# A change to a kernel

A Trainium2 kernel in raw Bass. Each change is traced through the code before it is run; then its result is given, and at the end why.

## The inputs

From the reference program:

~~~python
kernel_name = 'mk_adaln_ffn_d4_seqx_r8_ef7d70'
~~~

The reference program's inputs, by name, type and shape:

~~~text
x: float32 [4, 256, 256]
fside_BxSxS_0: float32 [4, 256, 256]
cond_512: float32 [4, 64]
L0_cond_w: float32 [256]
L0_cond_u: float32 [256]
L0_ffn_router_w: float32 [16, 256]
L0_ffn_w_gate: float32 [16, 256, 176]
L0_ffn_w_up: float32 [16, 256, 176]
L0_ffn_w_down: float32 [16, 176, 256]
L0_ffn_sh_gate: float32 [256, 704]
L0_ffn_sh_up: float32 [256, 704]
L0_ffn_sh_down: float32 [704, 256]
L0_ffn_sh_gate_w: float32 [256, 1]
L1_cond_w: float32 [256]
L1_cond_u: float32 [256]
L1_ffn_W_gate: float32 [16, 256]
L1_ffn_W_qkv: float32 [768, 256]
L2_cond_w: float32 [256]
L2_cond_u: float32 [256]
L2_ffn_weight: bfloat16 [256, 256]
L2_ffn_bias: bfloat16 [256]
L3_cond_w: float32 [256]
L3_cond_u: float32 [256]
L3_ffn_wg: float32 [256, 8]
L3_ffn_w1: float32 [8, 128, 256]
L3_ffn_w2: float32 [8, 256, 128]
~~~

## The kernel

This version passes the check below. Parts that the changes do not touch are left out, as marked.

~~~python
from contextlib import ExitStack
import numpy as np
import concourse.bass as bass
from concourse import mybir
from concourse.alu_op_type import AluOpType as ALU
F32 = mybir.dt.float32
F32R = mybir.dt.float32r
BF16 = mybir.dt.bfloat16
FP8 = mybir.dt.float8e4
ACT = mybir.ActivationFunctionType
AX = mybir.AxisListType
P = 128
LAYERS = 4
B, T, C, TE = 4, 256, 256, 64
N = B * T
CH = C // P
COLS = CH * N
HB = CH * B
PAIR = 2 * T
PAIRS = HB // 2
PAIR_ORDER = (0, 2, 1, 3)
Q4 = 512
TILES = N // P
E0, I_MOE, I_SH, K0 = 16, 176, 704, 4
GATES = E0 + 1
ROWS0 = E0 * I_MOE + I_SH
CHUNKS = -(-ROWS0 // (2 * P)) * 2
WCOLS = 2 * CH * P + C
RAWCOLS = WCOLS + P
# ... lines 30 to 35 stand in the diff
VGAP = 3 * HD
VW = 3 * VGAP + 2 * HD
GROUPS = 6
PCOLS = GROUPS * Q4
BLOCKS = 2 * B
CAP = 30.0
LOW = -3.0e38
def at_least(eng, sem, value):
    if isinstance(value, int) and value <= 0:
        return
    eng.wait_ge(sem, value)
def build(nc, a, out):
    ctx = ExitStack()
    with ctx:
        def sb(name, shape, dt=F32):
            return ctx.enter_context(nc.sbuf_tensor(name, shape, dt))
        def sem(name):
            return ctx.enter_context(nc.semaphore(name))
        bank = [ctx.enter_context(nc.psum_tensor(f"bank{i}", [P, Q4], F32)) for i in range(8)]
        x = sb("x", [P, COLS])
        f = sb("f", [P, COLS])
        mix = sb("mix", [P, LAYERS * COLS])
        sig = sb("sig", [P, 2, Q4])
# ... lines 59 to 85 left out
        identb = sb("identb", [P, P], BF16)
# ... lines 87 to 129 left out
        qs = sb1("qs", [P, HEADS // 2, N], F32R)
        negmask = sb1("negmask", [P, P], BF16)
# ... lines 132 to 135 left out
        keys_t = sb1("keys_t", [P, N], F32R)
        nmax = sb1("nmax", [P, 2, 2, HEADS // 2])
        nmx = sb1("nmx", [P, 2, 2, 2, HEADS // 2], F32R)
        nmx_t = sb1("nmx_t", [2 * HEADS, 2, P])
        pexp = [sb1(f"pexp{i}", [P, PCOLS]) for i in range(2)]
        rden = sb1("rden", [P // 2, Q4])
        yt = sb1("yt", [P, 2, T])
        own1.close()
        own2 = ExitStack()
        def sb2(name, shape, dt=F32):
            return own2.enter_context(nc.sbuf_tensor(name, shape, dt))
        xq = sb2("xq", [P, COLS], FP8)
        y2a = sb2("y2a", [P, 2, Q4], BF16)
        y2b = sb2("y2b", [P, 2, Q4], BF16)
        w3a_hi = sb2("w3a_hi", [P, CH, E3 * H3], F32R)
        w3a_lo = sb2("w3a_lo", [P, CH, E3 * H3], F32R)
        w3b_hi = sb2("w3b_hi", [P, E3, C], F32R)
# ... lines 153 to 161 stand in the diff
        w3b_raw = mix[:, 0:COLS].rearrange("p (e n) -> p e n", e=E3)
        ctx.enter_context(nc.allow_low_precision(reason="exact splits into float32r parts"))
        d_f = [sem("d_f0"), sem("d_f1")]
# ... lines 165 to 182 left out
        v_dscan = sem("v_dscan")
        v_nscan = sem("v_nscan")
        v_guard = sem("v_guard")
        v_den = sem("v_den")
        v_mix = sem("v_mix")
        c_sig = sem("c_sig")
        v_s = sem("v_s")
        c_shi = sem("c_shi")
        v_slo = sem("v_slo")
        p_slo = sem("p_slo")
        t_rout = sem("t_rout")
        v_r = sem("v_r")
        c_r = sem("c_r")
# ... lines 196 to 208 left out
        v_x = sem("v_x")
# ... lines 210 to 214 left out
        p_const = sem("p_const")
        d_spread = sem("d_spread")
        d_sel3 = sem("d_sel3")
        t_qc = sem("t_qc")
        c_qc = sem("c_qc")
# ... lines 220 to 226 stand in the diff
        v_red = sem("v_red")
        v_k1 = sem("v_k1")
        v_kst = sem("v_kst")
        v_val = sem("v_val")
        t_kt = sem("t_kt")
        c_kt = sem("c_kt")
        t_a = sem("t_a")
        v_nmax = sem("v_nmax")
        v_nmx = sem("v_nmx")
        t_nmx = sem("t_nmx")
# ... lines 237 to 241 left out
        t_pv = sem("t_pv")
        v_rden = sem("v_rden")
        v_y = sem("v_y")
# ... lines 245 to 256 left out
        v_h3 = sem("v_h3")
        c_h3 = sem("c_h3")
        v_h3lo = sem("v_h3lo")
        t_d3 = sem("t_d3")
# ... lines 261 to 282 left out
        def guard_den(v, st, part):
            cut = slice(part * T, (part + 1) * T)
            v.tensor_scalar(out=df[:, st, cut], in0=df[:, st, cut], scalar1=1e-8, scalar2=None,
                            op0=ALU.max).then_inc(v_guard, 1)
        def invert_den(v, st, part, quarter, k):
            cut = slice(part * T + quarter * P, part * T + (quarter + 1) * P)
            v.wait_ge(v_guard, 2 * k + part + 1)
            v.reciprocal(df[:, st, cut], df[:, st, cut]).then_inc(v_den, 1)
        def finish_mix(v, l, p, st, num):
            for j in range(2):
                cut = slice(j * T, (j + 1) * T)
# ... lines 294 to 296 left out
        def pool_dkv(g, l, p, st):
            g.tensor_tensor(out=dkv[:, st, :], in0=mixed(l, p * PAIR, PAIR), in1=f[:, p * PAIR:(p + 1) * PAIR],
                            op=ALU.mult).then_inc(p_dkv, 1)
        def pool_sums(g, l, p, st, k):
            g.wait_ge(v_dscan, 4 * (k + 1))
            g.tensor_tensor(out=df[:, st, :], in0=df[:, st, :], in1=db[:, st, :], op=ALU.add).then_inc(p_dsum, 1)
            g.wait_ge(c_ek, 2)
            g.wait_ge(p_dsum, k + 1)
            g.tensor_tensor(out=df[:, st, :], in0=df[:, st, :], in1=mixed(l, p * PAIR, PAIR), op=ALU.add).then_inc(p_den, 1)
            g.wait_ge(v_nscan, 4 * (k + 1))
            g.tensor_tensor(out=nf[:, st, :], in0=nf[:, st, :], in1=nb[:, st, :], op=ALU.add).then_inc(p_nsum, 1)
            g.wait_ge(p_nsum, k - PAIRS + 1)
            g.tensor_tensor(out=nf[:, st, :], in0=nf[:, st, :], in1=dkv[:, st, :], op=ALU.add).then_inc(p_num, 1)
        def chunk(i):
            return slice(PAIR_ORDER[i] * Q4, (PAIR_ORDER[i] + 1) * Q4)
        def of_batch(buf, b, layer=0):
            return buf[:, layer * COLS:(layer + 1) * COLS].rearrange("p (h n) -> p h n", h=CH)[:, :, b * T:(b + 1) * T]
        def halves(buf):
            return buf.rearrange("p (h n) -> p h n", h=CH)
        def sigmoid_of(c, l, i):
            c.wait_ge(v_x, (i + 1) if l == 1 else 4 + TILES + i + 1)
            c.wait_ge(v_s, 4 * l + i - 1)
            c.activation(sig[:, i % 2, :], x[:, chunk(i)], ACT.Sigmoid).then_inc(c_sig, 1)
        def high_of(c, l, i):
            c.wait_ge(v_s, 4 * l + i + 1)
            c.activation(s_hi[:, chunk(i)], s[:, chunk(i)], ACT.Copy).then_inc(c_shi, 1)
        R0 = 33
        R3 = R0 + 9
        ALIST = [[(r, m, nm) for m in range(0, 8, nm) for r in range(2)] for nm in (4, 2)]
# ... lines 326 to 331 stand in the diff
            w = T if kc == 0 else P
            at = (0 if kc == 0 else 8 * T) + (r * 4 + m) * w
            return buf[k % 2][:, at:at + nm * w]
        def cond_dve(v, l, add):
            add(0)
            add(1)
            for i in range(5):
                if i < 4:
                    v.wait_ge(c_sig, 4 * l + i + 1)
                    v.wait_ge(v_mix, 8 * l + 8)
                    if l == 3:
                        v.wait_ge(v_xq, 4)
                    v.tensor_tensor(out=s[:, chunk(i)], in0=sig[:, i % 2, :],
                                    in1=mix[:, l * COLS + chunk(i).start:l * COLS + chunk(i).stop], op=ALU.mult).then_inc(v_s, 1)
                if i < 2:
                    add(i + 2)
                if i >= 1:
                    v.wait_ge(c_shi, (4 if l == 1 else 8) + i)
                    v.tensor_tensor(out=s_lo[:, chunk(i - 1)], in0=s[:, chunk(i - 1)], in1=s_hi[:, chunk(i - 1)].bitcast(F32),
                                    op=ALU.subtract).then_inc(v_slo, 1)
        @block.sync
        def _(sp):
            sp.dma_start(temb[:, :, :], a["temb"].rearrange("(o b) t -> o b t", o=1).to_broadcast([P, B, TE])).then_inc(d_small, 16)
            sp.dma_start(wcol[:, :, :], a["w"]).then_inc(d_small, 16)
            sp.dma_start(ucol[:, :, :], a["u"]).then_inc(d_small, 16)
            for h in range(CH):
                sp.dma_start(f[:, h * N:(h + 1) * N], a["fT"][h * P:(h + 1) * P, :]).then_inc(d_f[h], 16)
# ... lines 359 to 387 left out
        def _(c):
# ... lines 389 to 393 left out
            for h in range(CH):
                cut = slice(h * N, (h + 1) * N)
                c.wait_ge(v_cap, 2 * h + 1)
                c.activation(ek[:, cut], ek[:, cut], ACT.Exp).then_inc(c_ek, 1)
                c.wait_ge(v_cap, 2 * h + 2)
                c.activation(mix[:, cut], mix[:, cut], ACT.Exp).then_inc(c_euk, 1)
            c.wait_ge(d_in, 32)
            for p in PAIR_ORDER:
                cut = slice(p * PAIR, (p + 1) * PAIR)
                c.activation(s[:, cut], x[:, cut], ACT.Sigmoid).then_inc(c_sig, 1)
            for k, p in enumerate(PAIR_ORDER):
                cut = slice(p * PAIR, (p + 1) * PAIR)
                c.wait_ge(v_s, k + 1)
# ... lines 407 to 419 stand in the diff
                    if last and n == 1:
                        c.wait_ge(d_w1, 32)
                        c.activation(wq_hi[:, :, :], w1raw[:, :, 0:C], ACT.Copy).then_inc(c_w1, 1)
                        c.activation(wkv_hi[:, :, :], w1raw[:, :, C:3 * C], ACT.Copy).then_inc(c_w1, 1)
                    c.wait_ge(t_g, 4 * i + n + 1)
                    at_least(c, v_up, 4 * i + n - 1)
                    c.activation(sil[:, hf, :], bank[4][:, :], ACT.Silu).then_inc(c_sil, 1)
                    if first and n == 0:
                        for j in range(2):
                            c.wait_ge(t_rtr, j + 1)
                            c.activation(gate_t[:, j * Q4:(j + 1) * Q4], bank[7 - j][0:2 * GATES, :], ACT.Copy).then_inc(c_gate, 1)
                    if hf == 0 and not (last and ch == 1):
                        at_least(c, t_down, 4 * i + 2 * ch)
                        c.wait_ge(d_raw[1 - ch], 16 * (i + 1 + ch))
                        c.activation(whi[1 - ch][:, :], raw[:, 1 - ch, :], ACT.Copy).then_inc(c_whi, 1)
# ... lines 435 to 446 left out
            for n in range(4):
# ... lines 448 to 451 left out
                c.activation(qc_hi[:, n % 2, (n // 2) * Q4:(n // 2 + 1) * Q4], bank[5 + n % 2][:, :], ACT.Copy).then_inc(c_qc, 1)
            def key_copy(t):
                c.wait_ge(t_kt, t + 1)
                c.activation(keys_t[:, t * P:(t + 1) * P], bank[6 + t % 2][:, 0:P], ACT.Copy).then_inc(c_kt, 1)
            for t in range(TILES + 3):
                if t < TILES:
                    c.wait_ge(t_kv, t + 1)
                    at_least(c, v_red, t - 1)
# ... lines 460 to 467 stand in the diff
                c.wait_ge(t_nmx, t + 1)
                at_least(c, d_nmx[t % 2], 32 * (t // 2))
                c.activation(nmx_t[:, t % 2, :], bank[6][0:2 * HEADS, 0:P], ACT.Copy).then_inc(c_nmx, 1)
            for t in range(AHEAD):
                maxima(t)
            for k in range(BLOCKS):
                for gi in range(GROUPS):
                    g = k * GROUPS + gi
                    c.wait_ge(t_b, g + 1)
                    kc, r, m, nm = BLIST[gi]
                    at_least(c, t_pv, k - 1)
                    c.activation(p_at(pexp, k, kc, r, m, nm), bank[2 + g % 2][:, :], ACT.Exp, scale=HD ** -0.5).then_inc(c_p, 1)
                    if gi == 1 and k >= 1 and k + AHEAD - 1 < TILES:
                        maxima(k + AHEAD - 1)
            for b in range(B):
                c.wait_ge(v_x, 4 + 2 * b + 2)
                c.wait_ge(v_s, 8 + b - 1)
                c.activation(halves(sig[:, b % 2, :]), of_batch(x, b), ACT.Sigmoid).then_inc(c_sig, 1)
            c.wait_ge(d_w3, 32)
            c.activation(w3a_hi[:, :, :], w3a_raw, ACT.Copy).then_inc(c_w3, 1)
            c.activation(w3b_hi[:, :, :], w3b_raw, ACT.Copy).then_inc(c_w3, 1)
            for i in range(6):
                if i < 4:
                    q = PAIR_ORDER[i]
                    c.wait_ge(t_l2, i + 1)
                    at_least(c, v_x, 4 + TILES + i - 1)
                    c.activation(y2a[:, i % 2, :], bank[q][:, :], ACT.Copy, scale=scale2[:, 0:1]).then_inc(c_y2, 1)
# ... lines 495 to 501 left out
            def hidden3(n):
                c.wait_ge(t_h3, n + 1)
# ... lines 504 to 510 stand in the diff
            for j in range(2):
                c.wait_ge(t_rtr, 2 + j + 1)
                c.activation(gate3_t[:, j * Q4:(j + 1) * Q4], bank[7 - j][0:2 * E3, :], ACT.Copy).then_inc(c_gate, 1)
            for n in range(2 * E3):
# ... lines 515 to 522 stand in the diff
            v.tensor_reduce(out=tsum[:, :], in_=temb[:, :, :], op=ALU.add, axis=AX.X).then_inc(v_tf, 1)
            v.memset(db[:, :, T - 1::T], 0.0).then_inc(v_zero, 1)
            v.memset(nb[:, :, T - 1::T], 0.0).then_inc(v_zero, 1)
            for h in range(CH):
                cut = slice(h * N, (h + 1) * N)
                v.wait_ge(d_f[h], 16)
                v.tensor_scalar(out=ek[:, cut], in0=f[:, cut], scalar1=CAP, scalar2=None, op0=ALU.min).then_inc(v_cap, 1)
                if h == 0:
                    v.wait_ge(d_small, 48)
                v.tensor_scalar(out=mix[:, cut], in0=f[:, cut], scalar1=ucol[:, 0, h:h + 1], scalar2=CAP,
                                op0=ALU.add, op1=ALU.min).then_inc(v_cap, 1)
            v.wait_ge(c_tf, 1)
            v.tensor_scalar(out=tdecay[:, :], in0=tf[:, :], scalar1=0.5, scalar2=0.5, op0=ALU.mult, op1=ALU.add).then_inc(v_tf, 1)
            for h in range(CH):
                v.tensor_scalar(out=tmul[:, h, :], in0=tf[:, :], scalar1=0.2, scalar2=0.8, op0=ALU.mult, op1=ALU.add).then_inc(v_tf, 1)
# ... lines 538 to 543 left out
            for k in range(PAIRS + 1):
# ... lines 545 to 552 left out
                if k >= 1:
# ... lines 554 to 560 left out
                    v.wait_ge(v_den, 4 * k)
                    v.wait_ge(t_num, k)
                    finish_mix(v, 0, p, (k - 1) % 2, bank[(k - 1) % 2])
                    cut = slice(p * PAIR, (p + 1) * PAIR)
                    v.wait_ge(v_mix, 2 * k)
                    v.wait_ge(c_sig, k)
                    v.tensor_tensor(out=s[:, cut], in0=s[:, cut], in1=mix[:, cut], op=ALU.mult).then_inc(v_s, 1)
            for l in range(1, LAYERS):
                for h in range(CH):
                    cut = slice(h * N, (h + 1) * N)
                    v.tensor_scalar(out=mix[:, l * COLS + h * N:l * COLS + (h + 1) * N], in0=f[:, cut],
                                    scalar1=ucol[:, l, h:h + 1], scalar2=CAP, op0=ALU.add, op1=ALU.min).then_inc(v_cap, 1)
            v.wait_ge(c_shi, PAIRS)
            v.tensor_tensor(out=s_lo[:, COLS - PAIR:COLS], in0=s[:, COLS - PAIR:COLS], in1=s_hi[:, COLS - PAIR:COLS].bitcast(F32),
                            op=ALU.subtract).then_inc(v_slo, 1)
            v.wait_ge(t_rout, 1)
            lg = bank[7][:, :].rearrange("p (t e) -> p t e", t=TILES)[:, :, 0:E0]
            v.tensor_reduce(out=rmax[:, :], in_=lg, op=ALU.max, axis=AX.X).then_inc(v_r, 1)
            v.wait_ge(v_r, 1)
            v.tensor_tensor(out=prob[:, :, 0:E0], in0=lg, in1=rmax[:, :].unsqueeze(2).to_broadcast([P, TILES, E0]),
                            op=ALU.subtract).then_inc(v_r, 1)
            v.memset(prob[:, :, E0:EP], -1.0).then_inc(v_r, 1)
            v.wait_ge(c_r, 1)
            v.tensor_reduce(out=rsum[:, :], in_=prob[:, :, 0:E0], op=ALU.add, axis=AX.X).then_inc(v_r, 1)
# ... lines 585 to 617 left out
            def body(i, wkv):
                l, p, k = wkv if wkv else (0, 0, 0)
                st = p % 2
                for n in range(4):
                    ch, hf = n // 2, n % 2
# ... lines 623 to 661 left out
            def queries_low(n):
                cut = slice((n // 2) * Q4, (n // 2 + 1) * Q4)
# ... lines 664 to 680 left out
            v.tensor_tensor(out=prob[:, :, 0:HEADS], in0=prob[:, :, 0:HEADS],
                            in1=rsum[:, :].unsqueeze(2).to_broadcast([P, TILES, HEADS]), op=ALU.mult).then_inc(v_r, 1)
            v.wait_ge(v_r, R0 + 6)
            v.tensor_reduce(out=rmax[:, :], in_=prob[:, :, 0:HEADS], op=ALU.max, axis=AX.X).then_inc(v_r, 1)
# ... lines 685 to 692 left out
            v.tensor_tensor(out=repl[:, :, 0:HEADS], in0=repl[:, :, 0:HEADS], in1=prob[:, :, 0:HEADS],
                            op=ALU.not_equal).then_inc(v_k1, 1)
            v.wait_ge(v_k1, TILES + 1)
# ... lines 696 to 703 stand in the diff
                v.wait_ge(v_red, t + 1)
                at_least(v, t_kt, t - 1)
                v.tensor_copy(kst[:, u, :, 0:REP:2, :],
                              kv1[:, u, 0, :].unsqueeze(1).unsqueeze(1).to_broadcast([P, 2, 2, HD])).then_inc(v_kst, 1)
                v.tensor_scalar(out=vals[:, t, VGAP:VGAP + HD], in0=kv1[:, u, 1, :], scalar1=rmax[:, t:t + 1], scalar2=None,
                                op0=ALU.mult).then_inc(v_val, 1)
# ... lines 710 to 740 stand in the diff
                v.tensor_tensor(out=of_batch(s, b), in0=halves(sig[:, b % 2, :]), in1=of_batch(mix, b, 2), op=ALU.mult).then_inc(v_s, 1)
                v.wait_ge(v_s, 8 + b + 1)
                v.tensor_reduce(out=peak[:, CH * b:CH * (b + 1)], in_=of_batch(s, b), op=ALU.max, axis=AX.X,
                                apply_absolute_value=True).then_inc(v_peak, 1)
            v.wait_ge(d_w23, 48)
            for k in range(CH):
# ... lines 747 to 764 stand in the diff
            for b in range(1, B):
                peak_of(b)
            v.wait_ge(v_peak, 6)
            v.tensor_reduce(out=peak2[:, 0:1], in_=peak[:, 0:CH * B], op=ALU.max, axis=AX.X).then_inc(v_peak, 1)
            v.tensor_reduce(out=peak2[:, 1:2], in_=peak[:, CH * B:CH * B + CH], op=ALU.max, axis=AX.X).then_inc(v_peak, 1)
# ... lines 770 to 772 left out
            v.reciprocal(peakinv[:, :], peakall[:, :]).then_inc(v_peak, 1)
            v.tensor_tensor(out=scale2[:, :], in0=peakall[:, 0:1], in1=peakall[:, 1:2], op=ALU.mult).then_inc(v_peak, 1)
            v.wait_ge(v_peak, 11)
            v.tensor_scalar(out=w2q[:, :, :], in0=w2in[:, :, :], scalar1=peakinv[:, 1:2], scalar2=None,
                            op0=ALU.mult, saturate=False).then_inc(v_wq2, 1)
# ... lines 778 to 808 left out
            v.reciprocal(rsum[:, :], rsum[:, :]).then_inc(v_r, 1)
            v.wait_ge(v_r, R3 + 6)
            v.tensor_tensor(out=prob[:, :, 0:E3], in0=prob[:, :, 0:E3],
                            in1=rsum[:, :].unsqueeze(2).to_broadcast([P, TILES, E3]), op=ALU.mult).then_inc(v_r, 1)
            v.wait_ge(v_r, R3 + 7)
            v.tensor_scalar(out=gates[:, :, 0:E3], in0=prob[:, :, 0:E3], scalar1=1.0, scalar2=None, op0=ALU.add).then_inc(v_r, 1)
            v.wait_ge(v_r, R3 + 8)
            v.tensor_tensor(out=gates[:, :, 0:E3], in0=gates[:, :, 0:E3], in1=prob[:, :, 0:E3], op=ALU.subtract).then_inc(v_r, 1)
            v.wait_ge(v_r, R3 + 9)
            v.tensor_tensor(out=gates[:, :, 0:E3], in0=gates[:, :, 0:E3], in1=repl[:, :, 0:E3], op=ALU.mult).then_inc(v_r, 1)
            v.wait_ge(v_r, R3 + 10)
            v.tensor_copy(gsplit3[:, :, 0, :], gates[:, :, 0:E3]).then_inc(v_r, 1)
            v.wait_ge(v_r, R3 + 11)
            v.tensor_tensor(out=gsplit3[:, :, 1, :], in0=gates[:, :, 0:E3], in1=gsplit3[:, :, 0, :].bitcast(F32),
                            op=ALU.subtract).then_inc(v_r, 1)
# ... lines 824 to 833 stand in the diff
                v.tensor_tensor(out=x[:, chunk(i)], in0=bank[PAIR_ORDER[i]][:, :], in1=x[:, chunk(i)], op=ALU.add).then_inc(v_x, 1)
        @block.gpsimd
        def _(g):
# ... lines 837 to 840 left out
            for k, p in enumerate(PAIR_ORDER):
                cut = slice(p * PAIR, (p + 1) * PAIR)
                g.wait_ge(c_ek, p // 2 + 1)
                g.tensor_tensor(out=ekv[:, cut], in0=ek[:, cut], in1=f[:, cut], op=ALU.mult).then_inc(p_ekv, 1)
# ... lines 845 to 851 left out
            for k, p in enumerate(PAIR_ORDER[:-1]):
                cut = slice(p * PAIR, (p + 1) * PAIR)
# ... lines 854 to 895 left out
            g.memset(kst[:, :, :, REP - 1, 0:2].bitcast(F32), 1.0).then_inc(p_const, 1)
            g.memset(vals[:, :, :], 0.0).then_inc(p_id, 1)
            g.wait_ge(p_id, 5)
            g.memset(vals[:, :, 2 * VGAP + HD:2 * VGAP + 2 * HD], 1.0).then_inc(p_const, 1)
            for t in range(TILES):
# ... lines 901 to 904 left out
                g.tensor_tensor(out=kv4, in0=kv4,
                                in1=repl[:, t, 0:HEADS].unsqueeze(1).unsqueeze(3).to_broadcast([P, 2, HEADS, HD]),
                                op=ALU.mult).then_inc(p_kv, 1)
            for i in range(BLOCKS * GROUPS):
                kc, r, m, nm = BLIST[i % GROUPS]
                g.wait_ge(c_p, i + 1)
                d = p_at(pexp, i // GROUPS, kc, r, m, nm).rearrange("p (m q) -> p m q", m=nm)[:, :, 0:P]
                g.affine_select(out=d, in_=d, compare_op=ALU.is_ge, fill=0.0, base=0,
                                pattern=[[0, 2 if kc == 0 else 4], [1, P]], channel_multiplier=-1).then_inc(p_sel, 1)
            g.wait_ge(v_peak, 8)
            g.partition_all_reduce(peakall[:, :], peak2[:, :], channels=P, reduce_op=bass.bass_isa.ReduceOp.max).then_inc(p_peak, 1)
            g.dma_start(sel3[:, :, :], a["sel3"]).then_inc(d_sel3, 16)
            g.wait_ge(c_w3, 1)
            g.tensor_tensor(out=w3a_lo[:, :, :], in0=w3a_raw, in1=w3a_hi[:, :, :].bitcast(F32), op=ALU.subtract).then_inc(p_w3, 1)
            g.wait_ge(c_w3, 2)
            g.tensor_tensor(out=w3b_lo[:, :, :], in0=w3b_raw, in1=w3b_hi[:, :, :].bitcast(F32), op=ALU.subtract).then_inc(p_w3, 1)
        @block.tensor
        def _(t):
            mm = nc.tensor.matmul
            t.wait_ge(p_id, 2)
            rv = bank[7][:, :].rearrange("p (t e) -> p t e", t=TILES)
            for k in range(PAIRS + 1):
                if k < PAIRS:
                    t.wait_ge(p_dkv, k + 1)
                    t.wait_ge(v_nscan, 4 * (k + 1))
                    at_least(t, v_mix, 2 * (k - 1))
                    mm(bank[k % 2][:, :], ident[:, :], dkv[:, k % 2, :], start=True, stop=False)
                    mm(bank[k % 2][:, :], ident[:, :], nf[:, k % 2, :], start=False, stop=False)
                    mm(bank[k % 2][:, :], ident[:, :], nb[:, k % 2, :], start=False, stop=True).then_inc(t_num, 1)
                if k in (PAIRS - 1, PAIRS):
                    t.wait_ge(v_s, 2 if k < PAIRS else 4)
                    t.wait_ge(d_in, 32)
                    for i in range(4 * (k - PAIRS + 1), 4 * (k - PAIRS + 2)):
                        for h in range(CH):
                            last = mm(rv[:, i, 0:GATES], s[:, h * N + i * P:h * N + (i + 1) * P], rw[:, h, :],
                                      start=(h == 0), stop=(h == CH - 1))
            last.then_inc(t_rout, 1)
            t.wait_ge(p_slo, 3)
            t.wait_ge(v_slo, 1)
            def down(slot, hf, n_done, first, last):
                t.wait_ge(c_hhi, n_done)
                t.wait_ge(v_hlo, n_done)
                for ch in range(CH):
                    cols = slice(2 * CH * P + ch * P, 2 * CH * P + (ch + 1) * P)
# ... lines 949 to 953 left out
            def body(i, first, final=False):
                for n in range(4):
                    ch, hf = n // 2, n % 2
# ... lines 957 to 968 left out
                    if first and n == 0:
                        t.wait_ge(v_r, R0)
                        for j in range(2):
                            for q in range(4):
                                last = nc.tensor.transpose(bank[7 - j][0:2 * GATES, q * P:(q + 1) * P],
                                                           gsplit[:, 4 * j + q, :, :].rearrange("p a e -> p (a e)").bitcast(F32),
                                                           ident[:, :])
                            last.then_inc(t_rtr, 1)
                        t.wait_ge(c_gate, 2)
                    at_least(t, v_hid, 4 * i + n)
                    mm(bank[6][:, :], whi[ch][0:2 * GATES, WCOLS:RAWCOLS], gate_t[:, hf * Q4:(hf + 1) * Q4],
                       start=True, stop=True).then_inc(t_cb, 1)
                    if not (first and n == 0):
                        down((ch - 1 + hf) % 2, 1 - hf, 4 * i + n, first and n in (1, 2), final and n == 3)
            body(0, True)
            with t.Fori(1, HALF_IT - 1) as i:
                body(i, False)
            body(HALF_IT - 1, False, True)
            down(1, 1, 4 * HALF_IT, False, True)
            def router(bk, w, width, n_s, j):
                t.wait_ge(v_s, n_s - 2 * (1 - j))
                r = bank[bk][:, :].rearrange("p (t e) -> p t e", t=TILES)
                for i in range(4 * j, 4 * j + 4):
                    for k in range(CH):
                        m = mm(r[:, i, 0:width], s[:, k * N + i * P:k * N + (i + 1) * P], w[:, k, :],
                               start=(k == 0), stop=(k == CH - 1))
                if j == 1:
                    m.then_inc(t_rout, 1)
            def key_rows(i):
                t.wait_ge(v_kst, 2 * i + 2)
                at_least(t, c_kt, i - 1)
# ... lines 1000 to 1005 left out
            for n in range(4):
# ... lines 1007 to 1009 left out
                at_least(t, v_qc, n - 1)
                w = slice((n % 2) * P, (n % 2 + 1) * P)
                for k in range(CH):
                    r = slice(k * N + (n // 2) * Q4, k * N + (n // 2 + 1) * Q4)
                    mm(bank[5 + n % 2][:, :], wq_hi[:, k, w], s_hi[:, r], start=(k == 0), stop=False)
                    mm(bank[5 + n % 2][:, :], wq_hi[:, k, w], s_lo[:, r], start=False, stop=False)
# ... lines 1016 to 1021 stand in the diff
                    for k in range(CH):
                        r = slice(k * N + i * P, k * N + (i + 1) * P)
                        mm(bank[i % 2][:, :], s_hi[:, r], wkv_hi[:, k, :], start=(k == 0), stop=False)
                        mm(bank[i % 2][:, :], s_lo[:, r], wkv_hi[:, k, :], start=False, stop=False)
                        last = mm(bank[i % 2][:, :], s_hi[:, r], wkv_lo[:, k, :], start=False, stop=(k == CH - 1))
                    last.then_inc(t_kv, 1)
                if i == 1:
                    t.wait_ge(v_qc, 4)
                if 1 <= i <= TILES:
# ... lines 1031 to 1057 stand in the diff
                nc.tensor.transpose(bank[6][0:2 * HEADS, 0:P], nmx[:, i % 2, :, :, :].rearrange("p r a m -> p (r a m)").bitcast(F32),
                                    ident[:, :]).then_inc(t_nmx, 1)
            def scores(g):
                k = g // GROUPS
                kc, r, m, nm = BLIST[g % GROUPS]
                m0 = (k % 2) * 4 + m
                at = (k // 2) * T
                rows = slice(r * HROWS, (r + 1) * HROWS)
                at_least(t, c_p, g - 1)
                mm(bank[2 + g % 2][:, :].rearrange("p (m q) -> p m q", m=nm), keys_t[rows, at + kc * P:at + (kc + 1) * P],
                   qs[rows, m0:m0 + nm, at + kc * P:at + T], start=True, stop=True).then_inc(t_b, 1)
            def times_values(k, part):
                jobs = [(0, 0), (1, 0), (1, 1), (1, 2), (1, 3), (0, 1), (0, 2), (0, 3)]
                if part == 0:
                    t.wait_ge(p_sel, GROUPS * (k + 1))
                    t.wait_ge(v_val, 2 * (k // 2) + 2)
                    t.wait_ge(p_const, 4)
                    at_least(t, v_y, 2 * (k - 1))
                for n in range(part * len(jobs) // 5, (part + 1) * len(jobs) // 5):
                    kc, j = jobs[n]
                    w = T - kc * P
                    weights = p_at(pexp, k, kc, j % 2, 0, 4).rearrange("p (g m q) -> p g m q", g=2, m=2)[:, :, j // 2, :]
                    values = vals[:, 2 * (k // 2) + kc, VGAP - j * HD:VGAP - j * HD + P]
                    last = mm(bank[k % 2][:, :].rearrange("p (g q) -> p g q", g=2)[:, :, T - w:T], values, weights,
# ... lines 1082 to 1092 stand in the diff
                    t.wait_ge(d_nmx[0], 32 * (k // 2 + 1))
                    t.wait_ge(d_nmx[1], 32 * (k // 2 + 1))
                for gi in range(GROUPS):
                    if k < BLOCKS:
                        scores(k * GROUPS + gi)
                    if k + AHEAD < TILES:
                        for ai in ASTEPS[(k + AHEAD) % 2][gi]:
                            scores_for_maxima(k + AHEAD, ai)
                    if gi == 1 and k >= 1 and k + AHEAD - 1 < TILES:
                        maxima_rows(k + AHEAD - 1)
# ... lines 1103 to 1105 left out
            for i, q in enumerate(PAIR_ORDER):
                t.wait_ge(v_xq, 2 if i < 2 else 4)
                for k in range(CH):
                    last = mm(bank[q][:, :], w2q[:, k, (q // 2) * P:(q // 2 + 1) * P],
# ... lines 1110 to 1113 left out
            def hidden3(n):
                e, hf = n // 2, n % 2
# ... lines 1116 to 1130 left out
            for j in range(2):
                for i in range(4):
                    last = nc.tensor.transpose(bank[7 - j][0:2 * E3, i * P:(i + 1) * P],
                                               gsplit3[:, 4 * j + i, :, :].rearrange("p a e -> p (a e)").bitcast(F32), ident[:, :])
                last.then_inc(t_rtr, 1)
            t.wait_ge(c_gate, 4)
            def down3(n):
                t.wait_ge(c_h3, n + 1)
                t.wait_ge(v_h3lo, n + 1)
                e, hf = n // 2, n % 2
# ... lines 1141 to 1149 stand in the diff
                if n + LEAD3 < 2 * E3:
# ... lines 1151 to 1158 stand in the diff
    cm = lambda v: np_.ascontiguousarray(np_.asarray(v).reshape(N, C).T)
    g = {k: np_.asarray(v) for k, v in inputs.items()}
    a = {"xT": cm(g["x"]), "fT": cm(g["fside_BxSxS_0"]), "temb": g["cond_512"]}
    for n in ("w", "u"):
        a[n] = np_.ascontiguousarray(np_.stack([g[f"L{l}_cond_{n}"].reshape(CH, P) for l in range(LAYERS)]).transpose(2, 0, 1))
    a["router"] = np_.ascontiguousarray(np_.concatenate([g["L0_ffn_router_w"].T, g["L0_ffn_sh_gate_w"]], axis=1))
    def rows(e, sh):
# ... lines 1166 to 1210 left out
~~~

## The check

Each version is built for the chip and then run in the instruction-level simulator with its race detector on. The run must end, and the outputs must be finite and agree with the reference within bounds. A version can fail by a data race, a semaphore race, a deadlock, NaN or inf, wrong values, a read of memory that it has not written, or a refusal by the build. The simulator fills memory that was never written with NaN and refuses most reads of bytes that still belong to an earlier tile.

## Change 1, to the kernel above

~~~diff
--- before.py
+++ after.py
@@ -30,6 +30,7 @@
 HEADS, HD = 16, 16
 E3, H3, K3 = 8, 128, 4
 LEAD3 = 4
+HID3 = 3
 ACT3 = LEAD3 + 2
 REP = 4
 HROWS = REP * HD
@@ -153,9 +154,9 @@
         w3b_lo = sb2("w3b_lo", [P, E3, C], F32R)
         sel3 = sb2("sel3", [2 * E3, E3, P], F32R)
         act3 = sb2("act3", [P, ACT3, Q4])
-        hid3 = sb2("hid3", [P, 2, Q4])
-        hid3_hi = sb2("hid3_hi", [P, 2, Q4], F32R)
-        hid3_lo = sb2("hid3_lo", [P, 2, Q4], F32R)
+        hid3 = sb2("hid3", [P, HID3, Q4])
+        hid3_hi = sb2("hid3_hi", [P, HID3, Q4], F32R)
+        hid3_lo = sb2("hid3_lo", [P, HID3, Q4], F32R)
         gate3_t = sb2("gate3_t", [2 * E3, N], F32R)
         own2.close()
         w3a_raw = f[:, :].rearrange("p (k n) -> p k n", k=CH)
@@ -220,7 +221,6 @@
         v_qc = sem("v_qc")
         t_qs = sem("t_qs")
         c_qs = sem("c_qs")
-        v_qs = sem("v_qs")
         t_kv = sem("t_kv")
         c_kv = sem("c_kv")
         p_kv = sem("p_kv")
@@ -326,6 +326,7 @@
         BLIST = [(kc, r, m, nm) for kc, nm in ((0, 2), (1, 4)) for m in range(0, 4, nm) for r in range(2)]
         AHEAD = 3
         ASTEPS = [[[0], [1], [2], [3], [], []], [[0, 1], [2, 3], [4], [5], [6], [7]]]
+        EARLY = {5: [(0, gi) for gi in range(4)], 6: [(1, gi) for gi in range(4)]}
         def a_before(t):
             return sum(len(ALIST[i % 2]) for i in range(t))
         def p_at(buf, k, kc, r, m, nm):
@@ -407,13 +408,16 @@
                 c.activation(s_hi[:, cut], s[:, cut], ACT.Copy).then_inc(c_shi, 1)
             c.wait_ge(d_raw[0], 16)
             c.activation(whi[0][:, :], raw[:, 0, :], ACT.Copy).then_inc(c_whi, 1)
-            for l in range(1, LAYERS):
+            def exp_euk(l):
                 c.wait_ge(v_cap, 2 * CH + 2 * l)
                 c.activation(mixed(l, 0, COLS), mixed(l, 0, COLS), ACT.Exp).then_inc(c_euk, 1)
+            exp_euk(1)
             c.wait_ge(v_r, 2)
             c.activation(prob[:, :, 0:E0], prob[:, :, 0:E0], ACT.Exp).then_inc(c_r, 1)
             c.wait_ge(t_rout, 1)
             c.activation(rsg[:, :], bank[7][:, :].rearrange("p (t e) -> p t e", t=TILES)[:, :, E0], ACT.Exp, scale=-1.0).then_inc(c_r, 1)
+            exp_euk(2)
+            exp_euk(3)
             def body(i, first, last):
                 for n in range(4):
                     ch, hf = n // 2, n % 2
@@ -460,8 +464,9 @@
                     c.activation(kvs[:, t % 2, :], bank[t % 2][:, :], ACT.Copy).then_inc(c_kv, 1)
                 if 1 <= t <= TILES:
                     u = t - 1
-                    c.wait_ge(t_qs, 2 * u + 1)
-                    c.activation(qs[:, u % 4 * 2, (u // 4) * Q4:(u // 4 + 1) * Q4], bank[2][:, :], ACT.Copy).then_inc(c_qs, 1)
+                    for j in range(2):
+                        c.wait_ge(t_qs, 2 * u + j + 1)
+                        c.activation(qs[:, u % 4 * 2 + j, (u // 4) * Q4:(u // 4 + 1) * Q4], bank[2 + j][:, :], ACT.Copy).then_inc(c_qs, 1)
                 if t >= 3:
                     key_copy(t - 3)
             def maxima(t):
@@ -504,7 +509,7 @@
                 at_least(c, v_h3, n - ACT3 + 1)
                 c.activation(act3[:, n % ACT3, :], bank[4 + n % 2][:, :], ACT.Relu).then_inc(c_act3, 1)
             for n in range(LEAD3):
-                if n == 2:
+                if n == 1:
                     c.wait_ge(v_r, R3 + 3)
                     c.activation(prob[:, :, 0:E3], prob[:, :, 0:E3], ACT.Exp).then_inc(c_r, 1)
                 hidden3(n)
@@ -515,8 +520,8 @@
                 if n + LEAD3 < 2 * E3:
                     hidden3(n + LEAD3)
                 c.wait_ge(v_h3, n + 1)
-                at_least(c, t_d3, n - 1)
-                c.activation(hid3_hi[:, n % 2, :], hid3[:, n % 2, :], ACT.Copy).then_inc(c_h3, 1)
+                at_least(c, t_d3, n - HID3 + 1)
+                c.activation(hid3_hi[:, n % HID3, :], hid3[:, n % HID3, :], ACT.Copy).then_inc(c_h3, 1)
         @block.vector
         def _(v):
             v.wait_ge(d_small, 48)
@@ -696,8 +701,24 @@
             v.wait_ge(p_const, 4)
             queries_low(2)
             queries_low(3)
+            def maxima_of(t, gi):
+                r, m, nm = ALIST[t % 2][gi]
+                v.wait_ge(t_a, a_before(t) + gi + 1)
+                v.tensor_reduce(out=nmax[:, t % 2, r, m:m + nm], in_=bank[4 + r][:, :].rearrange("p (m k) -> p m k", m=nm),
+                                op=ALU.max, axis=AX.X, negate=True).then_inc(v_nmax, 1)
+            def maxima_parts(t):
+                v.wait_ge(v_nmax, a_before(t + 1))
+                at_least(v, t_nmx, t - 1)
+                v.tensor_copy(nmx[:, t % 2, :, 0, :], nmax[:, t % 2, :, :]).then_inc(v_nmx, 1)
+                v.wait_ge(v_nmx, 2 * t + 1)
+                v.tensor_tensor(out=nmx[:, t % 2, :, 1, :], in0=nmax[:, t % 2, :, :], in1=nmx[:, t % 2, :, 0, :].bitcast(F32),
+                                op=ALU.subtract).then_inc(v_nmx, 1)
             for t in range(TILES):
                 u = t % 2
+                for tile, gi in EARLY.get(t, ()):
+                    maxima_of(tile, gi)
+                    if gi == len(ALIST[tile % 2]) - 1:
+                        maxima_parts(tile)
                 v.wait_ge(p_kv, t + 1)
                 v.tensor_reduce(out=kv1[:, u, :, :], in_=kvs[:, u, :].rearrange("p (a h d) -> p a d h", a=2, h=HEADS),
                                 op=ALU.add, axis=AX.X).then_inc(v_red, 1)
@@ -710,31 +731,22 @@
                 v.wait_ge(v_kst, 2 * t + 1)
                 v.tensor_tensor(out=kst[:, u, :, 1, :], in0=kv1[:, u, 0, :].unsqueeze(1).to_broadcast([P, 2, HD]),
                                 in1=kst[:, u, :, 0, :].bitcast(F32), op=ALU.subtract).then_inc(v_kst, 1)
-                v.wait_ge(t_qs, 2 * t + 2)
-                v.tensor_copy(qs[:, t % 4 * 2 + 1, (t // 4) * Q4:(t // 4 + 1) * Q4], bank[3][:, :]).then_inc(v_qs, 1)
-            def maxima_of(t, gi):
-                r, m, nm = ALIST[t % 2][gi]
-                v.wait_ge(t_a, a_before(t) + gi + 1)
-                v.tensor_reduce(out=nmax[:, t % 2, r, m:m + nm], in_=bank[4 + r][:, :].rearrange("p (m k) -> p m k", m=nm),
-                                op=ALU.max, axis=AX.X, negate=True).then_inc(v_nmax, 1)
-            def maxima_parts(t):
-                v.wait_ge(v_nmax, a_before(t + 1))
-                at_least(v, t_nmx, t - 1)
-                v.tensor_copy(nmx[:, t % 2, :, 0, :], nmax[:, t % 2, :, :]).then_inc(v_nmx, 1)
-                v.wait_ge(v_nmx, 2 * t + 1)
-                v.tensor_tensor(out=nmx[:, t % 2, :, 1, :], in0=nmax[:, t % 2, :, :], in1=nmx[:, t % 2, :, 0, :].bitcast(F32),
-                                op=ALU.subtract).then_inc(v_nmx, 1)
-            def block_end(k):
+            def block_end(k, step):
                 acc = bank[k % 2]
-                v.wait_ge(t_pv, k + 1)
-                v.reciprocal(rden[:, :], acc[P // 2:P, :]).then_inc(v_rden, 1)
-                v.wait_ge(v_rden, k + 1)
-                for j in range(2):
-                    v.tensor_tensor(out=yt[j * P // 2:(j + 1) * P // 2, k % 2, :], in0=acc[0:P // 2, j * T:(j + 1) * T],
-                                    in1=rden[:, j * T:(j + 1) * T], op=ALU.mult).then_inc(v_y, 1)
-                cut = slice((k % 2) * N + (k // 2) * T, (k % 2) * N + (k // 2 + 1) * T)
-                v.wait_ge(v_y, 2 * k + 2)
-                v.tensor_tensor(out=x[:, cut], in0=yt[:, k % 2, :], in1=x[:, cut], op=ALU.add).then_inc(v_x, 1)
+                if step == 0:
+                    v.wait_ge(t_pv, k + 1)
+                j = step // 2 if step < 3 else 1
+                cols = slice(j * T, (j + 1) * T)
+                if step % 2 == 0:
+                    v.reciprocal(rden[:, cols], acc[P // 2:P, cols]).then_inc(v_rden, 1)
+                else:
+                    v.wait_ge(v_rden, 2 * k + j + 1)
+                    v.tensor_tensor(out=yt[j * P // 2:(j + 1) * P // 2, k % 2, :], in0=acc[0:P // 2, cols],
+                                    in1=rden[:, cols], op=ALU.mult).then_inc(v_y, 1)
+                if step == 3:
+                    cut = slice((k % 2) * N + (k // 2) * T, (k % 2) * N + (k // 2 + 1) * T)
+                    v.wait_ge(v_y, 2 * k + 2)
+                    v.tensor_tensor(out=x[:, cut], in0=yt[:, k % 2, :], in1=x[:, cut], op=ALU.add).then_inc(v_x, 1)
             def peak_of(b):
                 v.wait_ge(c_sig, 8 + b + 1)
                 v.wait_ge(v_mix, 24)
@@ -747,18 +759,18 @@
                 v.tensor_reduce(out=peak[:, CH * B + k:CH * B + k + 1], in_=w2in[:, k, :], op=ALU.max, axis=AX.X,
                                 apply_absolute_value=True).then_inc(v_peak, 1)
             v.tensor_copy(b2[:, :], b2in[:, :]).then_inc(v_wq2, 1)
-            for t in range(AHEAD):
-                for gi in range(len(ALIST[t % 2])):
-                    maxima_of(t, gi)
-                maxima_parts(t)
+            for gi in range(len(ALIST[0])):
+                maxima_of(AHEAD - 1, gi)
+            maxima_parts(AHEAD - 1)
             for k in range(BLOCKS + 2):
                 for gi in range(GROUPS):
                     if k + AHEAD < TILES:
                         for ai in ASTEPS[(k + AHEAD) % 2][gi]:
                             maxima_of(k + AHEAD, ai)
-                    if gi == 1 and k >= 2:
-                        block_end(k - 2)
-                        if k == BLOCKS:
+                    if 1 <= gi <= 3 and k >= 2:
+                        for step in ((0,), (1, 2), (3,))[gi - 1]:
+                            block_end(k - 2, step)
+                        if k == BLOCKS and gi == 3:
                             peak_of(0)
                 if k + AHEAD < TILES:
                     maxima_parts(k + AHEAD)
@@ -824,10 +836,10 @@
             for n in range(2 * E3):
                 v.wait_ge(c_act3, n + 1)
                 v.wait_ge(t_cb3, n + 1)
-                v.tensor_tensor(out=hid3[:, n % 2, :], in0=bank[6 + n % 2][:, :], in1=act3[:, n % ACT3, :], op=ALU.mult).then_inc(v_h3, 1)
+                v.tensor_tensor(out=hid3[:, n % HID3, :], in0=bank[6 + n % 2][:, :], in1=act3[:, n % ACT3, :], op=ALU.mult).then_inc(v_h3, 1)
                 v.wait_ge(c_h3, n + 1)
-                at_least(v, t_d3, n - 1)
-                v.tensor_tensor(out=hid3_lo[:, n % 2, :], in0=hid3[:, n % 2, :], in1=hid3_hi[:, n % 2, :].bitcast(F32),
+                at_least(v, t_d3, n - HID3 + 1)
+                v.tensor_tensor(out=hid3_lo[:, n % HID3, :], in0=hid3[:, n % HID3, :], in1=hid3_hi[:, n % HID3, :].bitcast(F32),
                                 op=ALU.subtract).then_inc(v_h3lo, 1)
             for i in range(4):
                 v.wait_ge(t_d3, 2 * E3 - (1 if i < 2 else 0))
@@ -1016,6 +1028,18 @@
                     last = mm(bank[5 + n % 2][:, :], wq_lo[:, k, w], s_hi[:, r], start=False, stop=(k == CH - 1))
                 last.then_inc(t_qc, 1)
             t.wait_ge(d_spread, 16)
+            def scores_for_maxima(i, gi):
+                r, m0, nm = ALIST[i % 2][gi]
+                kw = P * (i % 2 + 1)
+                bk = bank[4 + r][:, :].rearrange("p (m k) -> p m k", m=nm)
+                at_least(t, v_nmax, a_before(i) + gi - 1)
+                mm(bk[:, :, kw - P:kw], identb[:, :], negmask[:, :].unsqueeze(1).to_broadcast([P, nm, P]),
+                   start=True, stop=False, skip_group_check=True)
+                rows = slice(r * HROWS, (r + 1) * HROWS)
+                for m in range(m0, m0 + nm):
+                    last = mm(bk[:, m - m0, :], qs[rows, m, i * P:(i + 1) * P], keys_t[rows, (i // 2) * T:(i // 2) * T + kw],
+                              start=False, stop=(m == m0 + nm - 1), skip_group_check=True)
+                last.then_inc(t_a, 1)
             for i in range(TILES + 2):
                 if i < TILES:
                     at_least(t, c_kv, i - 1)
@@ -1031,27 +1055,21 @@
                     for j in range(2):
                         m = (i - 1) % 4 * 2 + j
                         cols = slice(((i - 1) // 4) * Q4, ((i - 1) // 4 + 1) * Q4)
-                        at_least(t, (c_qs, v_qs)[j], i - 1)
+                        at_least(t, c_qs, 2 * (i - 2) + j + 1 if i >= 2 else 0)
                         mm(bank[2 + j][:, :], spread[:, 0, m % 4, :], qc_hi[:, m // 4, cols], start=True, stop=False)
                         mm(bank[2 + j][:, :], spread[:, 1, m % 4, :], qc_lo[:, m // 4, cols], start=False, stop=True).then_inc(t_qs, 1)
                 if i >= 2:
                     key_rows(i - 2)
+                if i in EARLY:
+                    if i == min(EARLY):
+                        t.wait_ge(c_qs, 8)
+                        t.wait_ge(c_kt, 2)
+                        t.wait_ge(p_const, 2)
+                    for tile, gi in EARLY[i]:
+                        scores_for_maxima(tile, gi)
             t.wait_ge(c_kt, TILES)
-            t.wait_ge(c_qs, TILES)
-            t.wait_ge(v_qs, TILES)
+            t.wait_ge(c_qs, 2 * TILES)
             t.wait_ge(p_const, 2)
-            def scores_for_maxima(i, gi):
-                r, m0, nm = ALIST[i % 2][gi]
-                kw = P * (i % 2 + 1)
-                bk = bank[4 + r][:, :].rearrange("p (m k) -> p m k", m=nm)
-                at_least(t, v_nmax, a_before(i) + gi - 1)
-                mm(bk[:, :, kw - P:kw], identb[:, :], negmask[:, :].unsqueeze(1).to_broadcast([P, nm, P]),
-                   start=True, stop=False, skip_group_check=True)
-                rows = slice(r * HROWS, (r + 1) * HROWS)
-                for m in range(m0, m0 + nm):
-                    last = mm(bk[:, m - m0, :], qs[rows, m, i * P:(i + 1) * P], keys_t[rows, (i // 2) * T:(i // 2) * T + kw],
-                              start=False, stop=(m == m0 + nm - 1), skip_group_check=True)
-                last.then_inc(t_a, 1)
             def maxima_rows(i):
                 t.wait_ge(v_nmx, 2 * i + 2)
                 at_least(t, c_nmx, i)
@@ -1082,11 +1100,10 @@
                               start=(n == 0), stop=(n == len(jobs) - 1), skip_group_check=True)
                 if part == 4:
                     last.then_inc(t_pv, 1)
-            for i in range(AHEAD):
-                for gi in range(len(ALIST[i % 2])):
-                    scores_for_maxima(i, gi)
-                if i >= 1:
-                    maxima_rows(i - 1)
+            maxima_rows(0)
+            maxima_rows(1)
+            for gi in range(len(ALIST[0])):
+                scores_for_maxima(AHEAD - 1, gi)
             maxima_rows(AHEAD - 1)
             for k in range(BLOCKS + 1):
                 if k % 2 == 0 and k < BLOCKS:
@@ -1141,9 +1158,9 @@
                 for ch in range(CH):
                     cols = slice(ch * P, (ch + 1) * P)
                     o = bank[2 * ch + hf][:, :]
-                    mm(o, w3b_hi[:, e, cols], hid3_hi[:, hf, :], start=(e == 0), stop=False)
-                    mm(o, w3b_hi[:, e, cols], hid3_lo[:, hf, :], start=False, stop=False)
-                    m = mm(o, w3b_lo[:, e, cols], hid3_hi[:, hf, :], start=False, stop=(e == E3 - 1))
+                    mm(o, w3b_hi[:, e, cols], hid3_hi[:, n % HID3, :], start=(e == 0), stop=False)
+                    mm(o, w3b_hi[:, e, cols], hid3_lo[:, n % HID3, :], start=False, stop=False)
+                    m = mm(o, w3b_lo[:, e, cols], hid3_hi[:, n % HID3, :], start=False, stop=(e == E3 - 1))
                 m.then_inc(t_d3, 1)
             for n in range(2 * E3):
                 e, hf = n // 2, n % 2
@@ -1151,8 +1168,9 @@
                     hidden3(n + LEAD3)
                 at_least(t, v_h3, n - 1)
                 mm(bank[6 + hf][:, :], sel3[:, e, :], gate3_t[:, hf * Q4:(hf + 1) * Q4], start=True, stop=True).then_inc(t_cb3, 1)
-                if n >= 1:
-                    down3(n - 1)
+                if n >= 2:
+                    down3(n - 2)
+            down3(2 * E3 - 2)
             down3(2 * E3 - 1)
 OUT_SHAPE = (B, T, C)
 def lay_out(np_, inputs):
~~~

### Trace

1. The diff, in order.
- `HID3 = 3`; `hid3`, `hid3_hi`, `hid3_lo` go from 2 to 3 slots.
- Semaphore `v_qs` is removed.
- `EARLY` is added: loop trips 5 and 6 carry maxima work of tiles 0 and 1.
- ScalarE: `exp_euk(2)` and `exp_euk(3)` move behind the router exponentials. It now copies both bank 2 and bank 3 into `qs`. The exp of `prob` in the third router moves from n == 2 to n == 1. `t_d3` waits follow `HID3`.
- VectorE: `maxima_of` and `maxima_parts` are defined earlier and run from `EARLY`; the `qs` copy is dropped; `block_end` is split into steps, `v_rden` twice per block; the prologue covers only tile `AHEAD - 1`; `hid3` indices change.
- TensorE: `scores_for_maxima` (banks 4, 5) runs from `EARLY`; `c_qs` counts double; the prologue is shortened; `down3` lags by two and indexes `n % HID3`.

2. Slots of `hid3`. VectorE writes slot n % 3 in trip n after its own `c_h3 >= n` wait from trip n-1. Slot reuse at n = 3 needs the reads of `hid3` at n = 0 done: ScalarE's read is covered by `c_h3 >= 1`, and VectorE's own read of trip 0 by its wait `c_h3 >= 2` in trip 1, which ScalarE raises only after its wait `v_h3 >= 2`, on a VectorE instruction behind that read. For `hid3_hi` at n = 3, ScalarE waits `t_d3 >= 1`, which is `down3(0)`. TensorE issues `down3(0)` in trip 2, behind `at_least(t, v_h3, 1)`. No cycle appears: `down3(n-2)` needs `c_h3` of n-1, which needs `t_d3 >= n-3`. Trips 14 and 15 are emptied by the two trailing calls. This closes.

3. The `euk` order. `exp_euk(2)` waits `v_cap >= 8` and `exp_euk(3)` waits 10. VectorE issues all of those before `v.wait_ge(t_rout, 1)`, and `t_rout` comes from TensorE, whose printed waits do not name `c_euk`. ScalarE's waits on `v_r >= 2` and `t_rout` are therefore met without layers 2 and 3. No circular wait is visible.

4. The `qs` copies. At trip u = t-1, ScalarE waits `t_qs >= 2u+1`, then `2u+2`, and increments `c_qs` each time. TensorE at i waits `c_qs >= 2*(i-2)+j+1`: i = 2 gives 1 and 2, i = 5 gives 7 and 8, i = 8 gives 13 and 14. Each is exactly the prior read of bank 2+j. After the loop it waits 16, equal to 8 tiles times 2. ScalarE writes F32R `qs` from PSUM, which is legal for that engine. The matching removal of `v_qs` leaves no printed user.

5. Data for the early tile 0. At i = 5, `c_qs >= 8` means u = 0..3, so `qs` slots 0..7 hold columns 0:512. `c_kt >= 2` means `keys_t` columns 0:256 are written. Tile 0 reads `qs` 0:128 and keys 0:128; tile 1 reads `qs` 128:256 and keys 0:256. Both are covered. `p_const >= 2` retains the threshold used later for `negmask`; its writer line is left out.

6. Do banks 4 and 5 collide with someone? Bank 5 was used by the query matmuls and TensorE passed `v_qc >= 4` at i = 1. The `queries_low` body that raises it is left out in part. Key transposes go to 6 and 7 (`bank[6 + t % 2]`). Reuse within the maxima uses `v_nmax >= a_before(i)+gi-1`: tile 0, gi = 2 waits for 1. The printed lines give no overlap.

7. Can trips 5 and 6 stall? TensorE at i = 5 has already issued `key_rows(3)`, needing `v_kst >= 8`, which is VectorE trip 3. Its gi = 2 needs `v_nmax >= 1`, made by VectorE at the top of trip 5. VectorE trip 4 needs `p_kv >= 5`, from the tile 4 products issued at i = 4. So tile 0 completes: `t_a` = 4, `v_nmax` = 4. `gi == len(ALIST[0]) - 1` is 3 == 3, so `maxima_parts(0)` runs and `v_nmx` = 2.

8. How many groups has tile 1? `ALIST = [[(r, m, nm) for m in range(0, 8, nm) for r in range(2)] for nm in (4, 2)]`. For nm = 4: m in {0, 4}, times 2 r, is 4 entries. For nm = 2: m in {0, 2, 4, 6}, times 2 r, is 8 entries. `ASTEPS[1]` agrees, listing indices 0 to 7. But `EARLY` has `6: [(1, gi) for gi in range(4)]`, only groups 0 to 3, and has no trip 7.

9. Is the rest of tile 1 done anywhere? In VectorE trip 6 the test is `gi == len(ALIST[1]) - 1`, that is gi == 7, never true, so `maxima_parts(1)` is not called there. The new VectorE prologue calls `maxima_of(AHEAD - 1, gi)` and `maxima_parts(AHEAD - 1)`, tile 2 alone. The main loop starts at tile k + AHEAD = 3. On TensorE the prologue issues `maxima_rows(0)`, `maxima_rows(1)`, then scores for tile 2. Groups 4 to 7 of tile 1 have no issuer on either engine.

10. Counts after the key loop. `t_a` = 4 + 4 = 8, `v_nmax` = 8, `v_nmx` = 2.
- TensorE: `maxima_rows(0)` waits `v_nmx >= 2`, met. `maxima_rows(1)` does `t.wait_ge(v_nmx, 2 * i + 2)`, that is 4, with the value at 2.
- VectorE: the next maxima call is `maxima_of(2, 0)`, waiting `t_a >= a_before(2) + 0 + 1` = 4 + 8 + 1 = 13, with the value at 8.
- ScalarE: `maxima(0)` passes, then `maxima(1)` waits `t_nmx >= 2`, with the value at 1.
The only remaining incrementers of `t_a` and `v_nmx` sit behind these waits. TensorE waits on VectorE and VectorE on TensorE, on every schedule.

11. The split `block_end`, briefly. Step 1 waits `v_rden >= 2k+1`, step 3 waits `2k+2`, and `v_y` still gains two per block. It lies behind the stall and is not reached. The own2 arrays grow by 6 KiB; the total of all arrays cannot be formed from the printed lines.

12. Weighing: the slot changes, the `c_qs` counts and the tile 0 early path hold. The short list for tile 1 leaves four groups unissued and `maxima_parts(1)` uncalled, which is certain and precedes any attention output. No earlier race is shown in the printed code. The forecast is a deadlock at `maxima_rows(1)` against `maxima_of(2, 0)`.

Verdict before the run: it deadlocks (chance of passing: 2 in 100).

### Result

The version deadlocked.

~~~text
DeadlockException: Deadlock detected!
simulate(): machine quiescent with 22 timeline(s) still parked — deadlock:
  core 0 I-102: parked on SemWait { wait: SyncWait { sync_type: semaphore, id: 174, ant_name: Some("c_nmx"), wait_mode: sem_ge_imm, wait_value: Some(2), wait_reg: None }, receive_overhead_ns: 0 }
  core 0 I-1539: parked on SemWait { wait: SyncWait { sync_type: semaphore, id: 170, ant_name: Some("t_a"), wait_mode: sem_ge_imm, wait_value: Some(13), wait_reg: None }, receive_overhead_ns: 7 }
  core 0 I-2220: parked on SemWait { wait: SyncWait { sync_type: semaphore, id: 178, ant_name: Some("c_p"), wait_mode: sem_ge_imm, wait_value: Some(1), wait_reg: None }, receive_overhead_ns: 35 }
[cut]
~~~

## Trying a fix

Steps 8 to 10 found this fault. `EARLY` issues only groups 0 to 3 of tile 1, so `t_a` ends at 8 where VectorE's I-1539 wants 13, and `c_nmx` stays at 1 where ScalarE's I-102 wants 2. The wait for `c_p` follows from the stall. The message is cut.

~~~diff
--- before.py
+++ after.py
@@ -327,5 +327,5 @@
         AHEAD = 3
         ASTEPS = [[[0], [1], [2], [3], [], []], [[0, 1], [2, 3], [4], [5], [6], [7]]]
-        EARLY = {5: [(0, gi) for gi in range(4)], 6: [(1, gi) for gi in range(4)]}
+        EARLY = {5: [(0, gi) for gi in range(4)], 6: [(1, gi) for gi in range(4)], 7: [(1, gi) for gi in range(4, 8)]}
         def a_before(t):
             return sum(len(ALIST[i % 2]) for i in range(t))
~~~

Trip 7 exists on both engines. Its groups raise `t_a` and `v_nmax` to 12, and group 7 triggers `maxima_parts(1)`, bringing `v_nmx` to 4, so `maxima_rows(1)` and `maxima_of(2, 0)` can proceed. TensorE in trip 7 needs only VectorE's trips up to 6, so no printed cycle arises. The stall hid the split `block_end` and the earlier third-router exp at n == 1, which rests partly on left-out waits; the risk is modest. Chance of passing: 90 in 100.

The patched version passed the check.

The pass confirms that the missing groups caused the stall; the patched version was not run on a chip. The patch cures the fault and gives up no part of the change; no other place needs mending. The forecast's "needs only VectorE's trips up to 6" is false: groups 6 and 7 wait for `v_nmax` 9 and 10, which VectorE raises at the top of trip 7. The forecast's "ScalarE's I-102" is not borne out either: the message names no engine, and the printed `maxima` on ScalarE raises `c_nmx` and waits for `t_nmx`. Which engine issues I-102 cannot be read from the printed lines; that `c_nmx` stays at 1 follows from `maxima(1)` being stuck on `t_nmx`. No hunk was tested alone.

## Why change 1 failed

The rule comes from the code: `a_before` counts every group of `ALIST`, so each group of a tile must be issued on both engines before any wait that counts past it. The old prologues ran `range(len(ALIST[i % 2]))` on TensorE and `range(len(ALIST[t % 2]))` on VectorE for all `AHEAD` tiles, which protected the passing kernel. A chip would be harmed too: the Trainium skill page on debugging hangs names unsatisfiable semaphore waits as a cause of a hang.

The trace in hindsight. The forecast of the trace was right, by the real cause. Steps 8 to 10 decided it.

Step 2 has a false number: "needs `c_h3` of n-1, which needs `t_d3 >= n-3`". `c_h3` reaches n-1 in ScalarE trip n-2, whose wait is (n-2) - `HID3` + 1 = n-4. The absence of a cycle stands.

Step 5 took `negmask`'s readiness from a threshold whose writer is left out. Step 6 rested on a partly unprinted `queries_low`. Step 1 listed the move of the `prob` exp to n == 1, and no later step tested it.

The patched version differs from the failing one only in `EARLY`, so its pass settles for the check, taken together, the early bank use, the third slot, the split `block_end` and that move.

To carry over. When a loop's prologue is spread over trips by a hand-written table, count the table's entries per tile against the list that defines the work and against the cumulative count used in the waits, here 4 for even tiles and 8 for odd ones.
